# Half-unit load semaphores, half-unit stores, and a single bias transfer ahead of the later preloads

A Trainium2 kernel in raw Bass, reviewed for correctness before it was run.

## The reference

~~~python
import numpy as np
import jax
import jax.numpy as jnp
def _softmax(x, axis=-1):
    return jax.nn.softmax(x, axis=axis)
def _gelu(x):
    return jax.nn.gelu(x, approximate=True)
def _silu(x):
    return jax.nn.silu(x)
def _sigmoid(x):
    return jax.nn.sigmoid(x)
def _layernorm(x, axis=-1, eps=1e-5):
    m = jnp.mean(x, axis=axis, keepdims=True)
    v = jnp.var(x, axis=axis, keepdims=True)
    return (x - m) / jnp.sqrt(v + eps)
def _scatter_add(tgt, idx, src, axis=0):
    return tgt.at[idx].add(src)
def _segment_sum(src, seg, n):
    return jax.ops.segment_sum(src, seg, n)
kernel_name = 'mk_conv_seq_d1_conv_nhwc64_3f3014'
def setup_inputs(seed: int = 0):
    np.random.seed(seed)
    _w = jnp.asarray
    def _rec_inputs():
        import jax
        import jax.numpy as jnp
        _gk = jax.random.key(seed)
        x = -8.161e-05 + 0.9999 * jax.random.normal(jax.random.fold_in(_gk, 1), (8, 512, 207, 64), jnp.float32)
        return x
    x = _rec_inputs()
    def _L0_conv_setup():
        import jax, jax.numpy as jnp
        import numpy as np
        from jax import lax
        _DEC_LO = np.array([-0.010597401784997278, 0.032883011666982945, 0.030841381835986965, -0.18703481171888114, -0.02798376941698385, 0.6308807679295904, 0.7148465705525415, 0.23037781330885523], dtype=np.float32)
        _DEC_HI = np.array([-0.23037781330885523, 0.7148465705525415, -0.6308807679295904, -0.02798376941698385, 0.18703481171888114, 0.030841381835986965, -0.032883011666982945, -0.010597401784997278], dtype=np.float32)
        _L = 8
        _LEVEL = 3
        _ANA_K = jnp.asarray(np.stack([_DEC_LO[::-1].copy(), _DEC_HI[::-1].copy()]))[:, None, :]
        _SYN_K = jnp.asarray(np.stack([_DEC_LO, _DEC_HI]))[None, :, :]
        def _dwt(sig):
            out = lax.conv_general_dilated(sig[:, None, :], _ANA_K, (2,), [(_L - 2, _L - 1)], dimension_numbers=('NCH', 'OIH', 'NCH'))
            return (out[:, 0], out[:, 1])
        def _idwt(ca, cd):
            lhs = jnp.stack([ca, cd], axis=1)
            out = lax.conv_general_dilated(lhs, _SYN_K, (1,), [(1, 1)], lhs_dilation=(2,), dimension_numbers=('NCH', 'OIH', 'NCH'))
            return out[:, 0]
        key = jax.random.key(seed)
        ks = jax.random.split(key, 4)
        B, T, N, D = (8, 512, 207, 64)
        x = jax.random.normal(ks[0], (B, T, N, D), dtype=jnp.float32)
        component_weights = jax.random.normal(ks[1], (_LEVEL + 1, 1, 1, D, 1), dtype=jnp.float32) * 0.2
        proj_w = jax.random.normal(ks[2], (D, D), dtype=jnp.float32) * (1.0 / np.sqrt(D).astype(np.float32))
        proj_b = jax.random.normal(ks[3], (D,), dtype=jnp.float32) * 0.01
        return {'x': x, 'component_weights': component_weights, 'proj_w': proj_w, 'proj_b': proj_b}
    _L0_conv_all = _L0_conv_setup()
    _L0_conv_in = {k: v for k, v in _L0_conv_all.items() if k in ('component_weights', 'proj_w', 'proj_b', )}
    del _L0_conv_all
    return {
        "x": x,
        "L0_conv_component_weights": _L0_conv_in["component_weights"],
        "L0_conv_proj_w": _L0_conv_in["proj_w"],
        "L0_conv_proj_b": _L0_conv_in["proj_b"],
    }
def reference(x, L0_conv_component_weights, L0_conv_proj_w, L0_conv_proj_b):
    import jax
    import jax.numpy as jnp
    def _L0_conv_ref(x, component_weights, proj_w, proj_b):
        import jax, jax.numpy as jnp
        import numpy as np
        from jax import lax
        _DEC_LO = np.array([-0.010597401784997278, 0.032883011666982945, 0.030841381835986965, -0.18703481171888114, -0.02798376941698385, 0.6308807679295904, 0.7148465705525415, 0.23037781330885523], dtype=np.float32)
        _DEC_HI = np.array([-0.23037781330885523, 0.7148465705525415, -0.6308807679295904, -0.02798376941698385, 0.18703481171888114, 0.030841381835986965, -0.032883011666982945, -0.010597401784997278], dtype=np.float32)
        _L = 8
        _LEVEL = 3
        _ANA_K = jnp.asarray(np.stack([_DEC_LO[::-1].copy(), _DEC_HI[::-1].copy()]))[:, None, :]
        _SYN_K = jnp.asarray(np.stack([_DEC_LO, _DEC_HI]))[None, :, :]
        def _dwt(sig):
            out = lax.conv_general_dilated(sig[:, None, :], _ANA_K, (2,), [(_L - 2, _L - 1)], dimension_numbers=('NCH', 'OIH', 'NCH'))
            return (out[:, 0], out[:, 1])
        def _idwt(ca, cd):
            lhs = jnp.stack([ca, cd], axis=1)
            out = lax.conv_general_dilated(lhs, _SYN_K, (1,), [(1, 1)], lhs_dilation=(2,), dimension_numbers=('NCH', 'OIH', 'NCH'))
            return out[:, 0]
        B, T, N, D = x.shape
        sig = x.transpose(0, 2, 3, 1).reshape(-1, T)
        a = sig
        details = []
        for _ in range(_LEVEL):
            a, d = _dwt(a)
            details.append(d)
        coeffs = [a] + details[::-1]
        w = component_weights.reshape(_LEVEL + 1, D)
        enh = []
        for i, c in enumerate(coeffs):
            m = c.shape[-1]
            enh.append((c.reshape(-1, D, m) * w[i][None, :, None]).reshape(-1, m))
        rec = enh[0]
        for d in enh[1:]:
            rec = _idwt(rec[:, :d.shape[-1]], d)
        Tr = rec.shape[-1]
        if Tr > T:
            rec = rec[:, :T]
        elif Tr < T:
            rec = jnp.pad(rec, ((0, 0), (0, T - Tr)))
        xr = rec.reshape(B, N, D, T).transpose(0, 3, 1, 2)
        return x + xr @ proj_w.T + proj_b
    def _gn(v, G=32, eps=1e-5):
        B_, H_, W_, C_ = v.shape
        g = v.reshape(B_, H_, W_, G, C_ // G)
        m = jnp.mean(g, axis=(1, 2, 4), keepdims=True)
        s = jnp.var(g, axis=(1, 2, 4), keepdims=True)
        return ((g - m) / jnp.sqrt(s + eps)).reshape(v.shape)
    def _ln_c(v, eps=1e-6):
        m = jnp.mean(v, axis=-1, keepdims=True)
        s = jnp.var(v, axis=-1, keepdims=True)
        return (v - m) / jnp.sqrt(s + eps)
    def _ln_t(v, eps=1e-5):
        m = jnp.mean(v, axis=-1, keepdims=True)
        s = jnp.var(v, axis=-1, keepdims=True)
        return (v - m) / jnp.sqrt(s + eps)
    def _to_tokens(v):
        B_, H_, W_, C_ = v.shape
        return v.reshape(B_, H_ * W_, C_)
    def _from_tokens(t, like):
        return t.reshape(like.shape)
    x = _L0_conv_ref(x, L0_conv_component_weights, L0_conv_proj_w, L0_conv_proj_b)
    return x
_drawn_inputs = setup_inputs
def setup_inputs(seed=0):
    import zlib
    import numpy as np
    out = dict(_drawn_inputs(seed))
    spreads = {}
    factors = {'L0_conv_proj_b': 4.73}
    for name, (base, spread) in spreads.items():
        noise = np.random.default_rng([zlib.crc32(name.encode()), seed]).standard_normal(out[name].shape)
        drawn = base * np.exp(spread * noise) if base else spread * noise
        out[name] = jnp.asarray(drawn.astype(out[name].dtype))
    for name, factor in factors.items():
        out[name] = (out[name] * factor).astype(out[name].dtype)
    return out
~~~

## The kernel before

This version passed the check below.

~~~python
import concourse.bass as bass
from concourse import mybir
from contextlib import ExitStack
import numpy as np
BATCH, TIME, NODES, CHANNELS = 8, 512, 207, 64
LEVELS = 3
COMPONENTS = LEVELS + 1
PERIOD = 2 ** LEVELS
WINDOW = 13 * PERIOD
WINDOWS = -(-TIME // WINDOW)
FULL_WINDOWS = TIME // WINDOW
LAST = TIME - FULL_WINDOWS * WINDOW
STEP = WINDOW // PERIOD
CORE = [STEP, STEP, 2 * STEP, 4 * STEP]
HALO = [6, 6, 5, 3]
HALO_COLS = sum(HALO)
COLS = WINDOW + HALO_COLS
PART_WINDOWS = [3, 2]
PART_FIRST = [0, PART_WINDOWS[0]]
PART_COLS = [n * WINDOW + HALO_COLS for n in PART_WINDOWS]
ALL_COLS = sum(PART_COLS)
SEAM = PART_COLS[0] - HALO_COLS
SEAM_END = PART_COLS[0] + HALO_COLS
CHUNK_NODES = 9
CHUNKS = NODES // CHUNK_NODES
CHUNK = CHUNK_NODES * CHANNELS
UNIT = 2 * CHUNK
UNITS = BATCH * CHUNKS // 2
PAIRS = 3
PAIR = 2 * CHANNELS
GROUP = PAIRS * PAIR
GROUPS = UNIT // GROUP
SLOTS = 4
TURNS = UNITS // SLOTS
COEF_BUFS = 2 * PAIRS
DEC_LO = np.array([-0.010597401784997278, 0.032883011666982945, 0.030841381835986965, -0.18703481171888114,
                   -0.02798376941698385, 0.6308807679295904, 0.7148465705525415, 0.23037781330885523], np.float32)
DEC_HI = np.array([-0.23037781330885523, 0.7148465705525415, -0.6308807679295904, -0.02798376941698385,
                   0.18703481171888114, 0.030841381835986965, -0.032883011666982945, -0.010597401784997278],
                  np.float32)
def first_col(w):
    part = int(w >= PART_FIRST[1])
    return part * PART_COLS[0] + (w - PART_FIRST[part]) * WINDOW
def level_matrices(n):
    taps = len(DEC_LO)
    m = (n + 2 * taps - 3 - taps) // 2 + 1
    ana = np.zeros((2, m, n))
    syn = np.zeros((2, n, m))
    for f, h in enumerate((DEC_LO, DEC_HI)):
        for k in range(m):
            for j in range(taps):
                t = 2 * k + j - (taps - 2)
                if 0 <= t < n:
                    ana[f, k, t] = h[taps - 1 - j]
        for t in range(n):
            for j in range(taps):
                q = t + j - 1
                if q >= 0 and q % 2 == 0 and q // 2 < m:
                    syn[f, t, q // 2] = h[j]
    return ana, syn
def column_layout():
    cols = []
    for lo, hi in (([0] * 4, HALO), (HALO, CORE), (CORE, [c + h for c, h in zip(CORE, HALO)])):
        for i in range(COMPONENTS):
            cols += [(i, k) for k in range(lo[i], hi[i])]
    return cols
def window_matrices():
    n, to_parent, from_parent = TIME, np.eye(TIME), np.eye(TIME)
    analysis, synthesis = [], []
    for _ in range(LEVELS):
        ana, syn = level_matrices(n)
        analysis.insert(0, ana[1] @ to_parent)
        synthesis.insert(0, from_parent @ syn[1])
        to_parent, from_parent = ana[0] @ to_parent, from_parent @ syn[0]
        n = ana.shape[1]
    analysis.insert(0, to_parent)
    synthesis.insert(0, from_parent)
    t0 = WINDOW
    a = np.zeros((WINDOW, COLS), np.float32)
    s = np.zeros((COLS + 1, WINDOW), np.float32)
    for c, (i, k) in enumerate(column_layout()):
        a[:, c] = analysis[i][CORE[i] + k, t0:t0 + WINDOW]
        s[c, :] = synthesis[i][t0:t0 + WINDOW, CORE[i] + k]
    s[COLS, :] = 1.0
    return a, s
def wavelet_mix(nc, x, comp_w, w_t, bias, analysis_m, synthesis_m, out):
    fp32 = mybir.dt.float32
    fp32r = mybir.dt.float32r
    ALU = mybir.AluOpType
    ACT = mybir.ActivationFunctionType
    def full_windows(ap):
        return ap[:, 0:FULL_WINDOWS * WINDOW].rearrange(
            "b (w p) (c n) d -> b c p w (n d)", p=WINDOW, n=CHUNK_NODES)
    def last_window(ap):
        return ap[:, FULL_WINDOWS * WINDOW:TIME].rearrange("b p (c n) d -> b c p (n d)", n=CHUNK_NODES)
    x_full, x_last, out_full, out_last = full_windows(x), last_window(x), full_windows(out), last_window(out)
    with ExitStack() as ctx:
        def sb(name, shape, dtype=fp32):
            return ctx.enter_context(nc.sbuf_tensor(name, shape, dtype))
        def pb(name, shape):
            return ctx.enter_context(nc.psum_tensor(name, shape, fp32))
        def sem(name):
            return ctx.enter_context(nc.semaphore(name))
        x_sb = [sb(f"x_sb{s}", [WINDOW, WINDOWS, UNIT]) for s in range(SLOTS)]
        analysis_sb = sb("analysis_sb", [WINDOW, COLS])
        synthesis_sb = sb("synthesis_sb", [COLS + 1, WINDOW])
        synthesis_hi = sb("synthesis_hi", [COLS + 1, WINDOW], fp32r)
        synthesis_lo = sb("synthesis_lo", [COLS + 1, WINDOW], fp32r)
        w_sb = sb("w_sb", [PAIR, PAIR])
        comp_sb = sb("comp_sb", [PAIR, COMPONENTS])
        scale_sb = sb("scale_sb", [PAIR, ALL_COLS])
        bias_sb = sb("bias_sb", [COLS + 1, GROUP])
        seam_sb = [sb(f"seam_sb{i}", [PAIR, HALO_COLS]) for i in range(2)]
        coefs_sb = [sb(f"coefs_sb{i}", [PAIR, ALL_COLS]) for i in range(COEF_BUFS)]
        proj_hi = [sb(f"proj_hi{w}", [COLS + 1, GROUP], fp32r) for w in range(WINDOWS)]
        proj_lo = [sb(f"proj_lo{w}", [COLS + 1, GROUP], fp32r) for w in range(WINDOWS)]
        coefs_ps = [pb(f"coefs_ps{i}", [PAIR, 2, 512]) for i in range(2)]
        proj_ps = [pb(f"proj_ps{i}", [128, 512]) for i in range(2)]
        synth_ps = [pb(f"synth_ps{i}", [128, 512]) for i in range(2)]
        cleared = sem("cleared")
        analysis_loaded = sem("analysis_loaded")
        comp_loaded = sem("comp_loaded")
        w_loaded = sem("w_loaded")
        consts_loaded = sem("consts_loaded")
        scale_built = sem("scale_built")
        hi_built = sem("hi_built")
        lo_built = sem("lo_built")
        loaded = [sem(f"loaded{s}") for s in range(SLOTS)]
        stored = [sem(f"stored{s}") for s in range(SLOTS)]
        analysed = sem("analysed")
        seam_added = sem("seam_added")
        scaled = sem("scaled")
        projected = sem("projected")
        hi_copied = sem("hi_copied")
        lo_copied = sem("lo_copied")
        synthesised = sem("synthesised")
        summed = sem("summed")
        CONSTS_LOADED = 16 * (1 + 2 * PAIRS)
        UNIT_DMAS = 4
        GROUPS_PER_TURN = SLOTS * GROUPS
        def rows(w):
            return WINDOW if w < FULL_WINDOWS else LAST
        block = ctx.enter_context(nc.Block())
        @block.sync
        def _(sp):
            def move_unit(turn, s, store):
                for half in range(2):
                    chunk = turn * (2 * SLOTS) + 2 * s + half
                    b, c = chunk // CHUNKS, chunk % CHUNKS
                    cols = slice(half * CHUNK, (half + 1) * CHUNK)
                    full, last = x_sb[s][:, 0:FULL_WINDOWS, cols], x_sb[s][0:LAST, FULL_WINDOWS, cols]
                    if store:
                        sp.dma_start(out_full[b, c], full).then_inc(stored[s], 16)
                        sp.dma_start(out_last[b, c], last).then_inc(stored[s], 16)
                    else:
                        sp.dma_start(full, x_full[b, c]).then_inc(loaded[s], 16)
                        sp.dma_start(last, x_last[b, c]).then_inc(loaded[s], 16)
            for s in range(SLOTS - 1):
                move_unit(0, s, store=False)
            def turn_of(turn, first=False, last=False):
                for s in range(SLOTS):
                    sp.wait_ge(summed, turn * (GROUPS_PER_TURN * WINDOWS) + (s + 1) * GROUPS * WINDOWS)
                    move_unit(turn, s, store=True)
                    if s == 0:
                        if not first:
                            sp.wait_ge(stored[SLOTS - 1], turn * (16 * UNIT_DMAS))
                        move_unit(turn, SLOTS - 1, store=False)
                    elif not last:
                        sp.wait_ge(stored[s - 1], turn * (16 * UNIT_DMAS) + 16 * UNIT_DMAS)
                        move_unit(turn + 1, s - 1, store=False)
            turn_of(0, first=True)
            with sp.Fori(1, TURNS - 1) as turn:
                turn_of(turn)
            turn_of(TURNS - 1, last=True)
            for s in range(SLOTS):
                sp.wait_ge(stored[s], TURNS * 16 * UNIT_DMAS)
        @block.gpsimd
        def _(pool):
            pool.wait_ge(comp_loaded, 2 * 16)
            for part in range(2):
                at = part * PART_COLS[0]
                for lo, hi, reps in (([0] * COMPONENTS, HALO, PART_WINDOWS[part] + 1),
                                     (HALO, CORE, PART_WINDOWS[part])):
                    for i in range(COMPONENTS):
                        n = hi[i] - lo[i]
                        for r in range(reps):
                            c = r * WINDOW + at
                            last = nc.gpsimd.tensor_copy(scale_sb[:, c:c + n],
                                                         comp_sb[:, i:i + 1].to_broadcast([PAIR, n]))
                        at += n
            last.then_inc(scale_built, 1)
        @block.tensor
        def _(pe):
            pe.wait_ge(analysis_loaded, 16)
            def analyse(turn, s, g, p, first):
                done = (turn * GROUPS_PER_TURN + s * GROUPS + g) * PAIRS + p
                local = (s * GROUPS + g) * PAIRS + p
                if p == 0 and g == 0:
                    pe.wait_ge(loaded[s], turn * (16 * UNIT_DMAS) + 16 * UNIT_DMAS)
                if not (first and local < 2):
                    pe.wait_ge(scaled, done - 1)
                col = g * GROUP + p * PAIR
                for w in range(WINDOWS):
                    part = int(w >= PART_FIRST[1])
                    at = first_col(w) - part * PART_COLS[0]
                    mm = nc.tensor.matmul(coefs_ps[local % 2][:, part, at:at + COLS],
                                          x_sb[s][0:rows(w), w, col:col + PAIR], analysis_sb[0:rows(w), :],
                                          start=w == PART_FIRST[part],
                                          stop=w == PART_FIRST[part] + PART_WINDOWS[part] - 1,
                                          skip_group_check=True)
                mm.then_inc(analysed, 1)
            def project(turn, s, g, w, first):
                done = turn * GROUPS_PER_TURN + s * GROUPS + g
                local = (s * GROUPS + g) * WINDOWS + w
                if not (first and local < 2):
                    pe.wait_ge(lo_copied, done * WINDOWS + (w - 1))
                for p in range(PAIRS):
                    if w == 0:
                        pe.wait_ge(scaled, done * PAIRS + p + 1)
                    coefs = coefs_sb[((s * GROUPS + g) * PAIRS + p) % COEF_BUFS]
                    at = first_col(w)
                    mm = nc.tensor.matmul(proj_ps[local % 2][0:COLS, p * PAIR:(p + 1) * PAIR],
                                          coefs[:, at:at + COLS], w_sb[:, :], start=True, stop=True)
                mm.then_inc(projected, 1)
            def synthesise(turn, s, g, w, first):
                done = turn * GROUPS_PER_TURN + s * GROUPS + g
                local = (s * GROUPS + g) * WINDOWS + w
                pe.wait_ge(lo_copied, done * WINDOWS + (w + 1))
                if not (first and local < 2):
                    pe.wait_ge(summed, done * WINDOWS + (w - 1))
                rec = synth_ps[local % 2][0:rows(w), 0:GROUP]
                nc.tensor.matmul(rec, synthesis_lo[:, 0:rows(w)], proj_hi[w][:, :], start=True, stop=False)
                nc.tensor.matmul(rec, synthesis_hi[:, 0:rows(w)], proj_lo[w][:, :], start=False, stop=False)
                nc.tensor.matmul(rec, synthesis_hi[:, 0:rows(w)], proj_hi[w][:, :], start=False,
                                 stop=True).then_inc(synthesised, 1)
            def turn_of(turn, first=False, last=False):
                for s in range(SLOTS):
                    for g in range(GROUPS):
                        def analyse_ahead(p):
                            if g + 1 < GROUPS:
                                analyse(turn, s, g + 1, p, first)
                            elif s + 1 < SLOTS:
                                analyse(turn, s + 1, 0, p, first)
                            elif not last:
                                analyse(turn + 1, 0, 0, p, False)
                        def synthesise_behind(w):
                            if g > 0:
                                synthesise(turn, s, g - 1, w, first)
                            elif s > 0:
                                synthesise(turn, s - 1, GROUPS - 1, w, first)
                            elif not first:
                                synthesise(turn - 1, SLOTS - 1, GROUPS - 1, w, False)
                        project(turn, s, g, 0, first)
                        analyse_ahead(0)
                        synthesise_behind(3)
                        project(turn, s, g, 1, first)
                        synthesise_behind(4)
                        analyse_ahead(1)
                        project(turn, s, g, 2, first)
                        synthesise(turn, s, g, 0, first)
                        project(turn, s, g, 3, first)
                        analyse_ahead(2)
                        synthesise(turn, s, g, 1, first)
                        project(turn, s, g, 4, first)
                        synthesise(turn, s, g, 2, first)
            for p in range(PAIRS):
                analyse(0, 0, 0, p, True)
            pe.wait_ge(w_loaded, 2 * 16)
            pe.wait_ge(lo_built, 2)
            turn_of(0, first=True)
            with pe.Fori(1, TURNS - 1) as turn:
                turn_of(turn)
            turn_of(TURNS - 1, last=True)
            for w in (3, 4):
                synthesise(TURNS - 1, SLOTS - 1, GROUPS - 1, w, False)
        @block.scalar
        def _(act):
            halves = [slice(side * CHANNELS, (side + 1) * CHANNELS) for side in range(2)]
            for half in halves:
                act.dma_start(comp_sb[half, :], comp_w).then_inc(comp_loaded, 16)
            act.dma_start(analysis_sb[:, :], analysis_m).then_inc(analysis_loaded, 16)
            act.wait_ge(cleared, 2)
            for half in halves:
                act.dma_start(w_sb[half, half], w_t).then_inc(w_loaded, 16)
            act.dma_start(synthesis_sb[:, :], synthesis_m).then_inc(consts_loaded, 16)
            for n in range(2 * PAIRS):
                act.dma_start(bias_sb[COLS:COLS + 1, n * CHANNELS:(n + 1) * CHANNELS],
                              bias).then_inc(consts_loaded, 16)
            act.wait_ge(consts_loaded, CONSTS_LOADED)
            nc.scalar.activation(synthesis_hi[:, :], synthesis_sb[:, :], ACT.Copy).then_inc(hi_built, 1)
            for w in range(WINDOWS):
                last = nc.scalar.activation(proj_hi[w][:, :], bias_sb[:, :], ACT.Copy)
            last.then_inc(hi_built, 1)
            act.wait_ge(lo_built, 2)
            def turn_of(turn, first=False):
                for s in range(SLOTS):
                    for g in range(GROUPS):
                        for w in range(WINDOWS):
                            done = (turn * GROUPS_PER_TURN + s * GROUPS + g) * WINDOWS
                            local = (s * GROUPS + g) * WINDOWS + w
                            act.wait_ge(projected, done + (w + 1))
                            if not (first and local < WINDOWS):
                                act.wait_ge(synthesised, done + (w + 1 - WINDOWS))
                            nc.scalar.activation(proj_hi[w][0:COLS, :], proj_ps[local % 2][0:COLS, 0:GROUP],
                                                 ACT.Copy).then_inc(hi_copied, 1)
            turn_of(0, first=True)
            with act.Fori(1, TURNS) as turn:
                turn_of(turn)
        @block.vector
        def _(dve):
            nc.vector.memset(w_sb[:, :], 0.0).then_inc(cleared, 1)
            nc.vector.memset(bias_sb[:, :], 0.0).then_inc(cleared, 1)
            dve.wait_ge(hi_built, 1)
            nc.vector.tensor_tensor(synthesis_lo[:, :], synthesis_sb[:, :], synthesis_hi[:, :].bitcast(fp32),
                                    ALU.subtract).then_inc(lo_built, 1)
            dve.wait_ge(hi_built, 2)
            for w in range(WINDOWS):
                last = nc.vector.tensor_tensor(proj_lo[w][:, :], bias_sb[:, :], proj_hi[w][:, :].bitcast(fp32),
                                               ALU.subtract)
            last.then_inc(lo_built, 1)
            dve.wait_ge(lo_built, 2)
            dve.wait_ge(scale_built, 1)
            def scale_pair(turn, s, g, p, first):
                done = turn * GROUPS_PER_TURN + s * GROUPS + g
                local = (s * GROUPS + g) * PAIRS + p
                ps, sbuf, seam = coefs_ps[local % 2], coefs_sb[local % COEF_BUFS], seam_sb[local % 2]
                own = SEAM_END - PART_COLS[0]
                dve.wait_ge(analysed, done * PAIRS + (p + 1))
                if p == 0 and not (first and s * GROUPS + g < 2):
                    dve.wait_ge(projected, done * WINDOWS - WINDOWS)
                nc.vector.tensor_copy(seam[:, :], ps[:, 0, SEAM:PART_COLS[0]]).then_inc(seam_added, 1)
                nc.vector.tensor_tensor(sbuf[:, 0:SEAM], ps[:, 0, 0:SEAM], scale_sb[:, 0:SEAM], ALU.mult)
                dve.wait_ge(seam_added, (done * PAIRS + p) * 2 + 1)
                nc.vector.tensor_tensor(seam[:, :], ps[:, 1, 0:HALO_COLS], seam[:, :],
                                        ALU.add).then_inc(seam_added, 1)
                nc.vector.tensor_tensor(sbuf[:, SEAM_END:ALL_COLS], ps[:, 1, own:PART_COLS[1]],
                                        scale_sb[:, SEAM_END:ALL_COLS], ALU.mult)
                dve.wait_ge(seam_added, (done * PAIRS + p) * 2 + 2)
                nc.vector.tensor_tensor(sbuf[:, SEAM:SEAM_END].rearrange("c (two k) -> c two k", two=2),
                                        seam[:, None, :].to_broadcast([PAIR, 2, HALO_COLS]),
                                        scale_sb[:, SEAM:SEAM_END].rearrange("c (two k) -> c two k", two=2),
                                        ALU.mult).then_inc(scaled, 1)
            def split_low(turn, s, g, w):
                done = (turn * GROUPS_PER_TURN + s * GROUPS + g) * WINDOWS
                local = (s * GROUPS + g) * WINDOWS + w
                dve.wait_ge(hi_copied, done + (w + 1))
                nc.vector.tensor_tensor(proj_lo[w][0:COLS, :], proj_ps[local % 2][0:COLS, 0:GROUP],
                                        proj_hi[w][0:COLS, :].bitcast(fp32), ALU.subtract).then_inc(lo_copied, 1)
            def add_window(turn, s, g, w):
                done = (turn * GROUPS_PER_TURN + s * GROUPS + g) * WINDOWS
                local = (s * GROUPS + g) * WINDOWS + w
                dve.wait_ge(synthesised, done + (w + 1))
                cols = x_sb[s][0:rows(w), w, g * GROUP:(g + 1) * GROUP]
                nc.vector.tensor_tensor(cols, synth_ps[local % 2][0:rows(w), 0:GROUP], cols,
                                        ALU.add).then_inc(summed, 1)
            def turn_of(turn, first=False, last=False):
                for s in range(SLOTS):
                    for g in range(GROUPS):
                        def scale_ahead(p):
                            if g + 1 < GROUPS:
                                scale_pair(turn, s, g + 1, p, first)
                            elif s + 1 < SLOTS:
                                scale_pair(turn, s + 1, 0, p, first)
                            elif not last:
                                scale_pair(turn + 1, 0, 0, p, False)
                        def add_behind(w):
                            if g > 0:
                                add_window(turn, s, g - 1, w)
                            elif s > 0:
                                add_window(turn, s - 1, GROUPS - 1, w)
                            elif not first:
                                add_window(turn - 1, SLOTS - 1, GROUPS - 1, w)
                        split_low(turn, s, g, 0)
                        scale_ahead(0)
                        add_behind(3)
                        split_low(turn, s, g, 1)
                        add_behind(4)
                        scale_ahead(1)
                        split_low(turn, s, g, 2)
                        add_window(turn, s, g, 0)
                        split_low(turn, s, g, 3)
                        scale_ahead(2)
                        add_window(turn, s, g, 1)
                        split_low(turn, s, g, 4)
                        add_window(turn, s, g, 2)
            for p in range(PAIRS):
                scale_pair(0, 0, 0, p, True)
            turn_of(0, first=True)
            with dve.Fori(1, TURNS - 1) as turn:
                turn_of(turn)
            turn_of(TURNS - 1, last=True)
            for w in (3, 4):
                add_window(TURNS - 1, SLOTS - 1, GROUPS - 1, w)
def kernel(x, L0_conv_component_weights, L0_conv_proj_w, L0_conv_proj_b):
    import concourse.bacc as bacc
    from concourse.bass_utils import run_bass_kernel_spmd
    analysis_m, synthesis_m = window_matrices()
    arrays = {
        "x": np.ascontiguousarray(x),
        "comp_w": np.ascontiguousarray(np.asarray(L0_conv_component_weights).reshape(COMPONENTS, CHANNELS).T),
        "w_t": np.ascontiguousarray(np.asarray(L0_conv_proj_w).T),
        "bias": np.ascontiguousarray(np.asarray(L0_conv_proj_b).reshape(1, CHANNELS)),
        "analysis_m": analysis_m,
        "synthesis_m": synthesis_m,
    }
    nc = bacc.Bacc("TRN2", target_bir_lowering=False, num_devices=1)
    args = [nc.dram_tensor(name, a.shape, mybir.dt.from_np(a.dtype), kind="ExternalInput").ap()
            for name, a in arrays.items()]
    out = nc.dram_tensor("out", (BATCH, TIME, NODES, CHANNELS), mybir.dt.float32, kind="ExternalOutput").ap()
    wavelet_mix(nc, *args, out)
    result = run_bass_kernel_spmd(nc, [arrays], core_ids=[0])
    return result.results[0]["out"]
~~~

## The change

The change lets work on a slot begin and drain in halves. The tensor engine starts a unit once its first 576 columns have landed, and each half is stored as soon as the groups covering it are summed. The bias arrives as one pre-tiled row of 384 values instead of six small transfers. The sync queue holds the preloads of slots 1 and 2 until the constants are in, so startup is not delayed behind bulk loads.

~~~diff
--- before.py
+++ after.py
@@ -124,9 +124,9 @@
         consts_loaded = sem("consts_loaded")
         scale_built = sem("scale_built")
         hi_built = sem("hi_built")
         lo_built = sem("lo_built")
-        loaded = [sem(f"loaded{s}") for s in range(SLOTS)]
+        loaded = [[sem(f"loaded{s}_{half}") for half in range(2)] for s in range(SLOTS)]
         stored = [sem(f"stored{s}") for s in range(SLOTS)]
         analysed = sem("analysed")
         seam_added = sem("seam_added")
         scaled = sem("scaled")
@@ -134,41 +134,46 @@
         hi_copied = sem("hi_copied")
         lo_copied = sem("lo_copied")
         synthesised = sem("synthesised")
         summed = sem("summed")
-        CONSTS_LOADED = 16 * (1 + 2 * PAIRS)
+        CONSTS_LOADED = 16 * 2
         UNIT_DMAS = 4
         GROUPS_PER_TURN = SLOTS * GROUPS
         def rows(w):
             return WINDOW if w < FULL_WINDOWS else LAST
         block = ctx.enter_context(nc.Block())
         @block.sync
         def _(sp):
-            def move_unit(turn, s, store):
+            def chunk_views(turn, s, half, full, last):
+                chunk = turn * (2 * SLOTS) + 2 * s + half
+                b, c = chunk // CHUNKS, chunk % CHUNKS
+                cols = slice(half * CHUNK, (half + 1) * CHUNK)
+                return ((full[b, c], x_sb[s][:, 0:FULL_WINDOWS, cols]),
+                        (last[b, c], x_sb[s][0:LAST, FULL_WINDOWS, cols]))
+            def load_unit(turn, s):
                 for half in range(2):
-                    chunk = turn * (2 * SLOTS) + 2 * s + half
-                    b, c = chunk // CHUNKS, chunk % CHUNKS
-                    cols = slice(half * CHUNK, (half + 1) * CHUNK)
-                    full, last = x_sb[s][:, 0:FULL_WINDOWS, cols], x_sb[s][0:LAST, FULL_WINDOWS, cols]
-                    if store:
-                        sp.dma_start(out_full[b, c], full).then_inc(stored[s], 16)
-                        sp.dma_start(out_last[b, c], last).then_inc(stored[s], 16)
-                    else:
-                        sp.dma_start(full, x_full[b, c]).then_inc(loaded[s], 16)
-                        sp.dma_start(last, x_last[b, c]).then_inc(loaded[s], 16)
-            for s in range(SLOTS - 1):
-                move_unit(0, s, store=False)
+                    for dram, slot in chunk_views(turn, s, half, x_full, x_last):
+                        sp.dma_start(slot, dram).then_inc(loaded[s][half], 16)
+            def store_chunk(turn, s, half):
+                for dram, slot in chunk_views(turn, s, half, out_full, out_last):
+                    sp.dma_start(dram, slot).then_inc(stored[s], 16)
+            load_unit(0, 0)
+            sp.wait_ge(consts_loaded, CONSTS_LOADED)
+            for s in range(1, SLOTS - 1):
+                load_unit(0, s)
             def turn_of(turn, first=False, last=False):
                 for s in range(SLOTS):
-                    sp.wait_ge(summed, turn * (GROUPS_PER_TURN * WINDOWS) + (s + 1) * GROUPS * WINDOWS)
-                    move_unit(turn, s, store=True)
+                    for half in range(2):
+                        groups = -(-(half + 1) * CHUNK // GROUP)
+                        sp.wait_ge(summed, turn * (GROUPS_PER_TURN * WINDOWS) + (s * GROUPS + groups) * WINDOWS)
+                        store_chunk(turn, s, half)
                     if s == 0:
                         if not first:
                             sp.wait_ge(stored[SLOTS - 1], turn * (16 * UNIT_DMAS))
-                        move_unit(turn, SLOTS - 1, store=False)
+                        load_unit(turn, SLOTS - 1)
                     elif not last:
                         sp.wait_ge(stored[s - 1], turn * (16 * UNIT_DMAS) + 16 * UNIT_DMAS)
-                        move_unit(turn + 1, s - 1, store=False)
+                        load_unit(turn + 1, s - 1)
             turn_of(0, first=True)
             with sp.Fori(1, TURNS - 1) as turn:
                 turn_of(turn)
             turn_of(TURNS - 1, last=True)
@@ -194,10 +199,10 @@
             pe.wait_ge(analysis_loaded, 16)
             def analyse(turn, s, g, p, first):
                 done = (turn * GROUPS_PER_TURN + s * GROUPS + g) * PAIRS + p
                 local = (s * GROUPS + g) * PAIRS + p
-                if p == 0 and g == 0:
-                    pe.wait_ge(loaded[s], turn * (16 * UNIT_DMAS) + 16 * UNIT_DMAS)
+                if p == 0 and g < 2:
+                    pe.wait_ge(loaded[s][g], turn * (8 * UNIT_DMAS) + 8 * UNIT_DMAS)
                 if not (first and local < 2):
                     pe.wait_ge(scaled, done - 1)
                 col = g * GROUP + p * PAIR
                 for w in range(WINDOWS):
@@ -282,11 +287,9 @@
             act.wait_ge(cleared, 2)
             for half in halves:
                 act.dma_start(w_sb[half, half], w_t).then_inc(w_loaded, 16)
             act.dma_start(synthesis_sb[:, :], synthesis_m).then_inc(consts_loaded, 16)
-            for n in range(2 * PAIRS):
-                act.dma_start(bias_sb[COLS:COLS + 1, n * CHANNELS:(n + 1) * CHANNELS],
-                              bias).then_inc(consts_loaded, 16)
+            act.dma_start(bias_sb[COLS:COLS + 1, :], bias).then_inc(consts_loaded, 16)
             act.wait_ge(consts_loaded, CONSTS_LOADED)
             nc.scalar.activation(synthesis_hi[:, :], synthesis_sb[:, :], ACT.Copy).then_inc(hi_built, 1)
             for w in range(WINDOWS):
                 last = nc.scalar.activation(proj_hi[w][:, :], bias_sb[:, :], ACT.Copy)
@@ -398,9 +401,9 @@
     arrays = {
         "x": np.ascontiguousarray(x),
         "comp_w": np.ascontiguousarray(np.asarray(L0_conv_component_weights).reshape(COMPONENTS, CHANNELS).T),
         "w_t": np.ascontiguousarray(np.asarray(L0_conv_proj_w).T),
-        "bias": np.ascontiguousarray(np.asarray(L0_conv_proj_b).reshape(1, CHANNELS)),
+        "bias": np.tile(np.asarray(L0_conv_proj_b).reshape(1, CHANNELS), (1, 2 * PAIRS)),
         "analysis_m": analysis_m,
         "synthesis_m": synthesis_m,
     }
     nc = bacc.Bacc("TRN2", target_bir_lowering=False, num_devices=1)
~~~

## The check

The check is the build for the chip, then a run in the instruction-level simulator with its race detector on. The run must end, and the outputs must be finite and agree with the reference within bounds. The ways it can end:

A. it passes
B. a data race: two accesses to the same memory (SBUF, PSUM or DRAM) that nothing orders, a PSUM bank conflict among them
C. a semaphore race: a wait that different increments can meet, or an increment or clear that is not ordered with a wait and can change what the wait sees
D. deadlock or hang: instructions wait on each other for ever, whether the build finds the cycle, the simulator stops, or the run times out
E. NaN or inf turns up in an output or on the way
F. wrong values: finite, but they differ from the reference by more than the check allows
G. a read of memory that was never written or still holds another tile's data, or an access out of bounds
H. the build refuses the kernel: no space, an operand or instruction that the hardware rules do not allow, or a check of the builder such as low-precision accumulation
I. the chip stops the program with an error

## The review, before the run

The geometry decides most questions. `CHUNK` is 576, `UNIT` 1152 and `GROUP` 384, so half 0 is columns 0–575 and half 1 is 576–1151. The groups cover 0–383, 384–767 and 768–1151, so group 1 straddles the halves.

**Loads into `x_sb` against the tensor engine.** `loaded[s][half]` receives two DMAs of 16 per turn, 32 in all. The wait is `turn * (8 * UNIT_DMAS) + 8 * UNIT_DMAS`, which is 32 per turn. The Trainium skill (DMA: Bandwidth & Descriptors) warns that a partial count on a shared semaphore proves nothing. Here every wait takes the whole total of both DMAs.

Group 0 needs only half 0 and waits on `loaded[s][0]`. Group 1 waits on `loaded[s][1]` at `p == 0`, before pair 1 reads columns 512–639. Group 2 follows in program order. The vector engine's in-place add inherits both waits through `analysed`, `projected` and `synthesised`.

**Half stores against the in-place adds.** `-(-(half + 1) * CHUNK // GROUP)` gives 2 for half 0 (−576 // 384 = −2) and 3 for half 1 (−1152 // 384 = −3). The adds run in order: windows 0, 1, 2 of a group, then 3 and 4 during the next group. Thus `summed` at `(s * GROUPS + 2) * 5` means groups 0 and 1 are complete, window 4 included. Columns 0–767 are then final, and the store reads 0–575. Concurrent adds of group 2 write 768–1151, which is disjoint.

**Slot reuse.** A reload waits for `stored[s - 1]` at `turn * 64 + 64`. That is all four stores of the turn, and the last two are issued only after group 3's sum. This also orders the earlier PE reads and the waits on both `loaded` semaphores before the next increments. Slot 3 uses `turn * 64` at the next turn's `s == 0`, which is again a full total. The closing wait is 23 × 64 = 1472, matching 23 turns of four DMAs.

**Constants.** `CONSTS_LOADED` is 32, from one synthesis DMA and one bias DMA. ACT and SP both wait for that total and nothing increments it later. The bias DMA still follows `act.wait_ge(cleared, 2)`, so it cannot collide with the memset of `bias_sb`. DRAM shape (1, 64 × 6) = (1, 384) equals `bias_sb[COLS:COLS + 1, :]`. Each block of 64 holds the same values as before, so row 124 is unchanged.

**Deadlock.** SP waits for `consts_loaded` after issuing slot 0. That needs only ACT's DMAs, `cleared`, and two memsets at the head of the vector program. None of these needs slots 1 or 2. In the steady state, slot 0's sums need at most slot 1's first group, and slot 1 is already preloaded. The intermediate `summed` wait comes before the old one and is met earlier.

**Views and loop values.** `chunk_views` forms the same `b, c` and slices as before, and load and store direction are correct. For `turn = 22` the last chunk is 183, giving b = 7, c = 22. No turn past the end is loaded.

**PSUM, coefficient buffers, split products.** These are untouched. Semaphores grow by four, to 28 in the body.

**Least trusted place.** It is the new concurrency inside one slot. PE reads window w, columns 0–383, while half 1's load writes columns 576–1151 of windows 0–3. Likewise, half 0's store runs beside group 2's adds. The bytes are disjoint but interleaved along the partition, so a detector that compared bounding ranges would object. The earlier version already issued both halves' loads into one slot with no wait between them, interleaved the same way. That supports exact tracking, although those loads shared one queue.

Chances: A 0.89, B 0.05, C 0.015, D 0.01, E 0.003, F 0.01, G 0.007, H 0.012, I 0.003.

Forecast: A

## The result

The version passed the check.

## Which parts matter

Each of these was run through the same check:

- the change without its part at lines 286 to 402 (from `for n in range(2 * PAIRS):`) of the kernel before: failed with a semaphore race ("SemaphoreRace: SP (I-57) waits for semaphore $104 consts_loaded >= 32, which can be met by Activation (I-3301) (incremented it to 16), Activation (I-3302) (incremented it to 32) and also by Activation (I-3306) (incremented it to 96), Activation (I-3307) (incremented it to 112): on hardware the wait may pass after either.")

## Why

**Constants.** `act.dma_start(synthesis_sb[:, :], synthesis_m).then_inc(consts_loaded, 16)` and `act.dma_start(bias_sb[COLS:COLS + 1, :], bias).then_inc(consts_loaded, 16)` are the only increments. They add up to 32, which is `CONSTS_LOADED = 16 * 2`. Both waiters, ACT and the new one on SP, ask for that full total.

The run with a part left out decides this place. It kept the six bias transfers, so there were seven increments reaching 112, while the waits still asked for 32. The detector refused SP's wait because the pair that reached 32 could meet it, and so could later transfers. The single bias transfer and the new constant therefore have to go together. By reading, ACT's own wait in that variant had the same defect, but the message names only SP.

The values also stay the same. `np.tile(..., (1, 2 * PAIRS))` gives shape (1, 384), the width of `bias_sb`, and each block of 64 equals one of the earlier transfers.

**Half loads.** Each `loaded[s][half]` gets two transfers, 32 per turn, and `pe.wait_ge(loaded[s][g], turn * (8 * UNIT_DMAS) + 8 * UNIT_DMAS)` asks for 32 × (turn + 1). Group 0 reads columns 0–383, inside half 0 (0–575). Group 1 starts at 384, and its pair 1 reads 512–639, which crosses 576. `g < 2` puts the wait on half 1 in front of group 1's first pair. Had the test stayed `g == 0`, with only half 0 awaited, pair 1 could read columns 576–639 before they landed (not run).

**Half stores.** `groups = -(-(half + 1) * CHUNK // GROUP)` gives 2 and then 3. The half 0 store reads columns 0–575 after groups 0 and 1, columns 0–767, are fully summed. Group 2 writes 768–1151, so its adds may overlap the store in time without sharing bytes. Plain floor division would give 1, and group 1's adds on 384–575 could run beside the store of half 0 (not run).

**Reuse of slots.** The reload still waits for 64 per turn on `stored[s - 1]`, or on `stored[SLOTS - 1]` for the last slot. That is all four stores, including the two that follow group 2. The next increments of `loaded` are issued after this wait, and so after the tensor engine has passed its waits for the current turn.

**Start.** In SP's code order `load_unit(0, 0)` comes first, then the wait on `consts_loaded`, then slots 1 and 2. The holder is ACT's pair of transfers. They come after `act.wait_ge(cleared, 2)`, which two memsets at the head of the vector program meet. Nothing in that chain needs slot 1 or 2.

The sums of slot 0 do need slot 1. The vector engine issues `scale_ahead(0)` before `add_behind(3)`. While it works on slot 1, group 0, that scaling belongs to slot 1, group 1, so both halves of slot 1 must have arrived. SP issues both in `load_unit` before its first wait on `summed`, so no cycle forms.

**Not settled.** Only the bias part was run left out. The half loads, the split stores and the placement of SP's wait are supported by the pass of the whole and by the counts above. No run shows whether the change saves time.

## On a chip

The Trainium skill (DMA: Bandwidth & Descriptors) says only a full semaphore count shows that the data has landed, and the waits on `loaded`, `stored` and `consts_loaded` all ask for full totals. Whether starting and draining by halves is faster on a chip, and how the values compare there, rests on nothing shown.

## The review in hindsight

The forecast was right. The one step that a further run tests was counting increments against the new constant: "`CONSTS_LOADED` is 32, from one synthesis DMA and one bias DMA", with nothing incrementing it later. The left-out run shows that the pass needs this equality, since seven transfers against a wait of 32 were refused.

The place it trusted least, half 0's store beside group 2's adds and half 1's load beside group 0's reads, is allowed by the detector in this run.

One step was wrong without changing the outcome: "slot 0's sums need at most slot 1's first group". In the vector program `scale_ahead(0)` precedes `add_behind(3)`. At slot 1, group 0 it scales a pair of slot 1, group 1, whose analysis waits on `loaded[1][1]`. The last sums of slot 0 therefore depend on both halves of slot 1. The argument survives because in every turn `load_unit` has issued both halves of slot 1 before SP waits on `summed` for that turn's slot 0. The review's "group 3's sum" is a slip for group 2, the third group. With finer load semaphores, such a miscount could matter if the second half were issued later.

## What to carry to other kernels

When transfers that share a semaphore are merged or split, recount every increment and change every waiter's threshold in the same edit. A threshold below the sum of the increments of transfers that may all be in flight at the wait is refused as a semaphore race, as the left-out run shows; a lower threshold met turn by turn, as on `loaded`, rests on the later increments being ordered after the wait. The Trainium skill (DMA: Bandwidth & Descriptors) gives the reason: a partial count does not tell which data has landed.
